# A change to a kernel

A Trainium2 kernel in raw Bass. Each change is traced through the code before it is run; then its result is given, and at the end why.

## The inputs

From the reference program:

~~~python
kernel_name = 'mk_recurrent_d2_jaxref_r8_86f47e'
~~~

The reference program's inputs, by name, type and shape:

~~~text
L0_attn_x: float32 [1, 2048, 128]
L0_attn_Wk: float32 [64, 128]
L0_attn_Wv: float32 [64, 128]
L0_attn_Wq: float32 [64, 128]
L0_attn_fast_alpha: float32 []
L0_attn_slow_alpha: float32 []
L0_attn_nm_w1: float32 [128, 64]
L0_attn_nm_b1: float32 [128]
L0_attn_nm_w2: float32 [64, 128]
L0_attn_nm_b2: float32 [64]
L0_attn_ir_w1: float32 [64, 128]
L0_attn_ir_b1: float32 [64]
L0_attn_ir_w2: float32 [1, 64]
L0_attn_ir_b2: float32 [1]
L0_attn_pw: float32 [3, 128]
L0_attn_Wo: float32 [128, 64]
L0_attn_norm_w: float32 [64]
L0_ffn_w1: float32 [8, 128, 352]
L0_ffn_w3: float32 [8, 128, 352]
L0_ffn_w2: float32 [8, 352, 128]
L1_attn_Wq: float32 [128, 128]
L1_attn_bq: float32 [128]
L1_attn_Wk: float32 [128, 128]
L1_attn_bk: float32 [128]
L1_attn_Wv: float32 [128, 128]
L1_attn_bv: float32 [128]
L1_attn_Wo: float32 [128, 128]
L1_attn_bo: float32 [128]
L1_attn_rel_bias: float32 [32, 16]
L1_attn_W1: float32 [128, 128]
L1_attn_b1: float32 [128]
L1_attn_W2: float32 [128, 128]
L1_attn_b2: float32 [128]
L1_ffn_w_up: float32 [512, 128]
L1_ffn_w_down: float32 [128, 512]
~~~

## The kernel

This version passes the check below. Parts that the changes do not touch are left out, as marked.

~~~python
import math
from contextlib import ExitStack
import concourse.bass as bass
from concourse import mybir
F32 = mybir.dt.float32
BF16 = mybir.dt.bfloat16
ALU = mybir.AluOpType
ACT = mybir.ActivationFunctionType
AX = mybir.AxisListType
P = 128
D = 128
DS = 64
T = 2048
NT = T // P
GT = 4
NG = NT // GT
GW = GT * P
FF = 352
FCH = [(0, 128), (128, 128), (256, 96)]
EPG = 2
ET = GT // EPG
KQV = 3 * DS + 3
LEVELS = 7
SURPRISE = float(math.log(0.7 / 0.3) * (1.0 + 1e-6))
NC = 16
DH = 8
# ... lines 27 to 31 left out
class Steps:
    def __init__(self, sem, names):
        self.sem, self.names, self.next = sem, names, 0
    def credit(self):
        return len(self.names)
    def now(self, name, turn):
        return (turn + 1) * len(self.names) + (self.names.index(name) + 1)
    def before(self, name, turn):
        return turn * len(self.names) + (self.names.index(name) + 1)
    def ends(self, name):
        assert self.names[self.next] == name, (name, self.names[self.next])
        self.next += 1
        return self.sem, 1
def hold(engine, held, sem, value):
    engine.wait_ge(sem, value)
    engine.sem_inc(held, 1)
def memory_and_ffn_phase(nc, ctx, sb, sem, banks, c, w, keep, state, nlast, x_dram, w1_dram, w3_dram, w2_dram):
    R4 = range(GT)
    xg = sb("xg", [P, GT, D], F32)
    stats = sb("stats", [P, GT, 6], F32)
    mv = sb("mv", [P, GT, 2], F32)
    rstd = sb("rstd", [P, GT], F32)
    xn = sb("xn", [P, GT, D], F32)
    xnT = sb("xnT", [P, GW], F32)
    kqv = sb("kqv", [P, GT, KQV], F32)
    sq = sb("sq", [P, GT, 2, DS], F32)
    ss = sb("ss", [P, GT, 2], F32)
    rn = sb("rn", [P, GT, 2], F32)
    kqn = sb("kqn", [P, GT, 2, DS], F32)
    qkp = sb("qkp", [P, GT, DS], F32)
    qk = sb("qk", [P, GT], F32)
    fm = sb("fm", [P, GW], F32)
    nmh = sb("nmh", [P, GW], F32)
    nuT = sb("nuT", [DS, GW], F32)
    uslow = sb("uslow", [P, GT], F32)
    pmax = sb("pmax", [P, GT], F32)
    psh = sb("psh", [P, GT, 3], F32)
    pex = sb("pex", [P, GT, 3], F32)
    psum_ = sb("psum_", [P, GT], F32)
    prec = sb("prec", [P, GT], F32)
    path = sb("path", [P, GT, 3], F32)
    w1e = sb("w1e", [P, EPG, FF], F32)
    w3e = sb("w3e", [P, EPG, FF], F32)
    w2e = sb("w2e", [P, EPG, len(FCH), D], F32)
    hsil = sb("hsil", [P, 2, ET * P], F32)
    hT = sb("hT", [P, EPG, len(FCH), ET * P], F32)
    gsil = sb("gsil", [P, GT, D], F32)
# ... lines 79 to 91 stand in the diff
    dsq = sb("dsq", [P, GT, DS], F32)
    err = sb("err", [P, GT], F32)
    uneu = sb("uneu", [P, GT], F32)
    udiag = sb("udiag", [P, GT, P], F32)
    na = sb("na", [DS, GW], F32)
    nb = sb("nb", [DS, GW], F32)
    nst = sb("nst", [DS, GW], F32)
    coef = sb("coef", [P, GT, 5], F32)
    ctmp = sb("ctmp", [P, GT, 2], F32)
    srcc = sb("srcc", [P, GT, 5, DS], F32)
    o = sb("o", [P, GT, DS], F32)
    osq = sb("osq", [P, GT, DS], F32)
    oss = sb("oss", [P, GT], F32)
    orn = sb("orn", [P, GT], F32)
    on = sb("on", [P, GT, DS], F32)
    oT = sb("oT", [DS, GW], F32)
    sg = sb("sg", [P, GT, D], F32)
    x1 = sb("x1", [P, GT, D], F32)
    xn1 = sb("xn1", [P, GT, D], F32)
    xn1T = sb("xn1T", [P, GW], F32)
    qkf = sb("qkf", [P, 2, GW], F32)
    r1 = sb("r1", [P, 2, GW], F32)
    qkparts = sb("qkparts", [P, 2, 3, GW], BF16)
    x_loaded = sem("x_loaded")
    parts_stored = sem("parts_stored")
# ... lines 117 to 141 stand in the diff
    block = ctx.enter_context(nc.Block())
    @block.sync
    def _(sp):
        sp.sem_inc(parts_stored, 64)
        with sp.Fori(0, NG) as g:
            sp.wait_ge(dve_s.sem, dve_was("x1", g))
            sp.dma_start(xg[:], x_dram[bass.ds(g * GT, GT)].rearrange("t p d -> p t d")).then_inc(x_loaded, 16)
            for e in range(EPG):
                sp.wait_ge(pe_s.sem, pe_was("down", g))
                sp.dma_start(w1e[:, e, :], w1_dram[bass.ds(g * EPG + e, 1)].rearrange("e p f -> p (e f)")).then_inc(w_loaded[e], 16)
                sp.dma_start(w3e[:, e, :], w3_dram[bass.ds(g * EPG + e, 1)].rearrange("e p f -> p (e f)")).then_inc(w_loaded[e], 16)
                sp.dma_start(w2e[:, e, 0:2, :], w2_dram[bass.ds(g * EPG + e, 1), 0:256, :]
                             .rearrange("e (c p) d -> p (e c) d", p=P)).then_inc(w_loaded[e], 16)
                sp.dma_start(w2e[0:96, e, 2, :], w2_dram[bass.ds(g * EPG + e, 1), 256:352, :]
                             .rearrange("e p d -> p (e d)")).then_inc(w_loaded[e], 16)
            sp.wait_ge(pool_s.sem, pool_at("lo", g))
# ... lines 158 to 162 left out
    def _(pe):
        mm, tr = nc.tensor.matmul, nc.tensor.transpose
        ident = c["ident"]
        pe.sem_inc(pe_s.sem, pe_s.credit())
        with pe.Fori(0, NG) as g:
            pe.wait_ge(dve_s.sem, dve_at("xn", g))
            for i in R4:
                ins = tr(b[0][:, i * P:(i + 1) * P], xn[:, i, :], ident[:])
            ins.then_inc(*pe_s.ends("xT"))
            pe.wait_ge(dve_s.sem, dve_at("xT", g))
            mm(b[6][:], w["fm"][:], xnT[:], start=True, stop=True).then_inc(*pe_s.ends("fm"))
            for h in range(2):
                for i in range(2):
                    n = 2 * h + i
                    ins = mm(b[1 + h][:, i * 256:i * 256 + KQV], xnT[:, n * P:(n + 1) * P], w["kqv"][:],
                             start=True, stop=True)
                ins.then_inc(*pe_s.ends(f"kqv{h}"))
            pe.wait_ge(act_s.sem, act_at("vT", g))
            mm(b[7][:], w["nm1"][:], fm[0:DS, :], start=True, stop=True).then_inc(*pe_s.ends("nmh"))
            pe.wait_ge(act_s.sem, act_at("hir", g))
            for i in R4:
                ins = mm(b[4][:, i:i + 1], fm[DS:P, i * P:(i + 1) * P], w["ir2"][DS:P, :], start=True, stop=True)
# ... lines 185 to 265 stand in the diff
            ins.then_inc(*pe_s.ends("ubc"))
            hold(pe, held, dve_s.sem, dve_at("nst", g))
            for i in R4:
                ins = tr(b[7][:, i * DS:(i + 1) * DS], nst[:, i * P:(i + 1) * P], ident[0:DS, 0:DS])
            ins.then_inc(*pe_s.ends("nsT"))
            hold(pe, held, dve_s.sem, dve_at("on", g))
            for i in R4:
                ins = tr(b[6][0:DS, i * P:(i + 1) * P], on[:, i, :], ident[:])
            ins.then_inc(*pe_s.ends("oT"))
            pe.wait_ge(act_s.sem, act_at("oT", g))
            for i in R4:
                ins = mm(b[7][:, i * P:(i + 1) * P], oT[:, i * P:(i + 1) * P], w["wo"][:], start=True, stop=True)
            ins.then_inc(*pe_s.ends("out"))
            pe.wait_ge(dve_s.sem, dve_at("xn1", g))
            for i in R4:
                ins = tr(b[0][:, i * P:(i + 1) * P], xn1[:, i, :], ident[:])
            ins.then_inc(*pe_s.ends("x1T"))
            pe.wait_ge(dve_s.sem, dve_at("x1T", g))
# ... lines 284 to 290 left out
    def _(dve):
        v = nc.vector
        dve.sem_inc(dve_s.sem, dve_s.credit())
        with dve.Fori(0, NG) as g:
            def own(name):
                dve.wait_ge(dve_s.sem, dve_at(name, g))
            dve.wait_ge(x_loaded, g * 16 + 16)
            for i in R4:
                ins = v.bn_stats(stats[:, i, :], xg[:, i, :])
            ins.then_inc(*dve_s.ends("stats"))
            hold(dve, held, dve_s.sem, dve_at("stats", g))
            for i in R4:
                ins = v.bn_aggr(mv[:, i, :], stats[:, i, :])
            ins.then_inc(*dve_s.ends("mv"))
            dve.wait_ge(pool_s.sem, pool_at("rstd", g))
            for i in R4:
                ins = v.tensor_scalar(xn[:, i, :], xg[:, i, :], mv[:, i, 0:1], rstd[:, i:i + 1], ALU.subtract, ALU.mult)
            ins.then_inc(*dve_s.ends("xn"))
            dve.wait_ge(pe_s.sem, pe_at("xT", g))
            v.tensor_copy(xnT[:], b[0][:]).then_inc(*dve_s.ends("xT"))
            for h in range(2):
                dve.wait_ge(pe_s.sem, pe_at(f"kqv{h}", g))
                v.tensor_copy(kqv[:, 2 * h:2 * h + 2, :], b[1 + h][:].rearrange("p (t f) -> p t f", t=2)[:, :, 0:KQV]).then_inc(*dve_s.ends(f"kqv{h}"))
            dve.wait_ge(pool_s.sem, pool_at("sq", g))
            v.tensor_reduce(ss[:], sq[:], AX.X, ALU.add).then_inc(*dve_s.ends("ss"))
            dve.wait_ge(pool_s.sem, pool_at("rn", g))
# ... lines 317 to 358 stand in the diff
            v.scalar_tensor_tensor(dif[:], psm[:], -0.5, kqv[:, :, 2 * DS:3 * DS], ALU.mult, ALU.add).then_inc(*dve_s.ends("dif"))
            dve.wait_ge(pool_s.sem, pool_at("dsq", g))
            v.tensor_reduce(err[:], dsq[:], AX.X, ALU.add).then_inc(*dve_s.ends("err"))
            own("err")
            v.tensor_scalar(uneu[:], err[:], SURPRISE, None, ALU.is_gt).then_inc(*dve_s.ends("uneu"))
            own("uneu")
            for i in R4:
                ins = v.tensor_scalar(udiag[:, i, :], c["ident"][:], uneu[:, i:i + 1], None, ALU.mult)
            ins.then_inc(*dve_s.ends("udiag"))
            dve.wait_ge(pe_s.sem, pe_at("ubc", g))
            v.tensor_scalar(na[:], b[6][0:DS, :], -0.1, 1.0, ALU.mult, ALU.add).then_inc(*dve_s.ends("na"))
            v.scalar_tensor_tensor(nb[:], b[6][0:DS, :], 0.1, nuT[:], ALU.mult, ALU.mult).then_inc(*dve_s.ends("nb"))
            own("nb")
            v.tensor_tensor_scan(nst[:], na[:], nb[:], nlast[:, 0:1], ALU.mult, ALU.add).then_inc(*dve_s.ends("nst"))
            own("nst")
            v.tensor_copy(nlast[:], nst[:, GW - 1:GW]).then_inc(*dve_s.ends("nlast"))
            dve.wait_ge(pool_s.sem, pool_at("srcc", g))
            v.tensor_reduce(o[:], srcc[:].rearrange("p t s d -> p t d s"), AX.X, ALU.add).then_inc(*dve_s.ends("o"))
            dve.wait_ge(pool_s.sem, pool_at("osq", g))
            v.tensor_reduce(oss[:], osq[:], AX.X, ALU.add).then_inc(*dve_s.ends("oss"))
            dve.wait_ge(pool_s.sem, pool_at("orn", g))
# ... lines 380 to 392 left out
            dve.wait_ge(pool_s.sem, pool_at("rstd1", g))
            v.tensor_copy(keep["x1"][:, bass.ds(g * GT, GT), :], x1[:])
            for i in R4:
                ins = v.tensor_scalar(xn1[:, i, :], x1[:, i, :], mv[:, i, 0:1], rstd[:, i:i + 1], ALU.subtract, ALU.mult)
            ins.then_inc(*dve_s.ends("xn1"))
            dve.wait_ge(pe_s.sem, pe_at("x1T", g))
            v.tensor_copy(xn1T[:], b[0][:]).then_inc(*dve_s.ends("x1T"))
            own("x1T")
            v.tensor_copy(keep["xn1"][:, bass.ds(g * GT, GT), :], xn1[:])
            dve.wait_ge(pe_s.sem, pe_at("v", g))
            v.tensor_tensor(keep["v"][:, bass.ds(g * (GT * NC), GT * NC), :].rearrange("p (t c) d -> p t (c d)", t=GT), b[4][:].rearrange("p (t d) -> p t d", d=D),
                            w["bv_row"][:].unsqueeze(1).broadcast_to((P, GT, D)), ALU.add).then_inc(*dve_s.ends("v"))
    @block.scalar
    def _(act):
        a = nc.scalar.activation
        act.sem_inc(act_s.sem, act_s.credit())
        with act.Fori(0, NG) as g:
            act.wait_ge(pe_s.sem, pe_at("fm", g))
            nc.scalar.copy(fm[0:DS, :], b[6][0:DS, :]).then_inc(*act_s.ends("vT"))
            a(fm[DS:P, :], b[6][DS:P, :], ACT.Gelu, bias=w["irb1"][DS:P, :]).then_inc(*act_s.ends("hir"))
            act.wait_ge(pe_s.sem, pe_at("nmh", g))
# ... lines 414 to 439 stand in the diff
            nc.scalar.mul(oT[:], b[6][0:DS, :], w["normw"][:, 0:1]).then_inc(*act_s.ends("oT"))
            for n, name in enumerate("qk"):
                act.wait_ge(pe_s.sem, pe_at(name, g))
                if n == 0:
                    act.wait_ge(pool_s.sem, pool_was("lo", g))
                a(qkf[:, n, :], b[1 + n][:], ACT.Identity, bias=w["l1b"][:, n:n + 1]).then_inc(*act_s.ends(name))
            act.wait_ge(pe_s.sem, pe_at("vT", g))
            a(keep["vT"][:, bass.ds(g * GW, GW)], b[3][:], ACT.Identity, bias=w["l1b"][:, 2:3]).then_inc(*act_s.ends("vT1"))
    @block.gpsimd
    def _(pool):
        p_ = nc.gpsimd
        pool.sem_inc(pool_s.sem, pool_s.credit())
        with pool.Fori(0, NG) as g:
            def own(name):
                hold(pool, held, pool_s.sem, pool_at(name, g))
            def power(name, out, in_, n):
                p_.tensor_tensor(out, in_, c["mhalf"][:, 0:n], ALU.pow).then_inc(*pool_s.ends(name))
            hold(pool, held, dve_s.sem, dve_at("mv", g))
            p_.tensor_scalar(rstd[:], mv[:, :, 1], 1e-5, None, ALU.add).then_inc(*pool_s.ends("ve"))
            own("ve")
            power("rstd", rstd[:], rstd[:], GT)
            hold(pool, held, dve_s.sem, dve_at("kqv1", g))
            kq = kqv[:, :, 0:2 * DS]
            p_.tensor_tensor(sq[:].rearrange("p t s d -> p t (s d)"), kq, kq, ALU.mult).then_inc(*pool_s.ends("sq"))
            hold(pool, held, dve_s.sem, dve_at("ss", g))
            p_.tensor_scalar(rn[:], ss[:], 1e-24, None, ALU.max).then_inc(*pool_s.ends("nc"))
            own("nc")
# ... lines 467 to 489 stand in the diff
            p_.tensor_tensor(ctmp[:, :, 0], path[:, :, 0], qk[:], ALU.mult)
            p_.tensor_tensor(ctmp[:, :, 1], path[:, :, 1], qk[:], ALU.mult).then_inc(*pool_s.ends("c0"))
            own("c0")
            p_.tensor_scalar(coef[:, :, 2], ctmp[:, :, 0], c["be"][:, 0:1], None, ALU.mult)
# ... lines 494 to 499 stand in the diff
                             coef[:].rearrange("p t s -> p (t s)").unsqueeze(2).broadcast_to((P, GT * 5, DS)), ALU.mult).then_inc(*pool_s.ends("srcc"))
            hold(pool, held, dve_s.sem, dve_at("o", g))
            p_.tensor_tensor(osq[:], o[:], o[:], ALU.mult).then_inc(*pool_s.ends("osq"))
            hold(pool, held, dve_s.sem, dve_at("oss", g))
            p_.tensor_scalar(orn[:], oss[:], 1.0 / DS, 1e-6, ALU.mult, ALU.add).then_inc(*pool_s.ends("ov"))
            own("ov")
            power("orn", orn[:], orn[:], GT)
            hold(pool, held, dve_s.sem, dve_at("mv1", g))
            p_.tensor_scalar(rstd[:], mv[:, :, 1], 1e-5, None, ALU.add).then_inc(*pool_s.ends("ve1"))
            own("ve1")
            power("rstd1", rstd[:], rstd[:], GT)
            hold(pool, held, act_s.sem, act_at("k", g))
            hold(pool, held, parts_stored, g * 64 + 64)
            parts = [qkparts[:, :, j, :] for j in range(3)]
            p_.tensor_copy(parts[0], qkf[:]).then_inc(*pool_s.ends("hi"))
            own("hi")
            p_.tensor_tensor(r1[:], qkf[:], parts[0], ALU.subtract).then_inc(*pool_s.ends("r1"))
# ... lines 517 to 522 left out
def attention_phase(nc, ctx, sb, sem, ps, c, keep):
    PAIRS = [(a, b) for a in range(3) for b in range(3)]
# ... lines 525 to 556 left out
    held, ready = sem("held"), sem("ones_set")
# ... lines 558 to 596 left out
    pe_s = Steps(sem("pe_b"), sum((pe_names(j) for j in JR), []))
    dve_s = Steps(sem("dve_b"), sum((dve_names(j) for j in JR), []))
    act_s = Steps(sem("act_b"), sum((act_names(j) for j in JR), []))
    pool_s = Steps(sem("pool_b"), [f"vh{j}" for j in JR])
# ... lines 601 to 607 left out
    def load_head(sp, n, j):
        for r, pair in enumerate(PAIRS):
            for side, buf in ((0, qb[j]), (1, kb[j])):
                src = keep["parts"][bass.ds(n, 1), side, pair[side]].rearrange("n (c d) t -> d (n c) t", d=DH)
# ... lines 612 to 618 left out
    def _(sp):
# ... lines 620 to 638 left out
    def _(pe):
        mm = nc.tensor.matmul
# ... lines 641 to 645 left out
            return nc.tensor.transpose(ps[0:NC, OB, 0:P], nmx[:], c["ident"][:])
# ... lines 647 to 687 left out
                        ins = nc.tensor.transpose(ps[:, OB + half, t * P:(t + 1) * P], oq[:, half, t * P:(t + 1) * P], c["ident"][:])
# ... lines 689 to 709 left out
    def _(act):
# ... lines 711 to 726 left out
    def _(dve):
# ... lines 728 to 795 left out
    def _(pool):
# ... lines 797 to 806 left out
def output_phase(nc, ctx, sb, sem, banks, c, w, keep, x_out, d):
    R4 = range(GT)
# ... lines 809 to 846 left out
    stats = sb("stats", [P, GT, 6], F32)
    mv = sb("mv", [P, GT, 2], F32)
    rstd = sb("rstd", [P, GT], F32)
    ab = sb("ab", [P, GT, D], F32)
    abT = sb("abT", [P, GW], F32)
    hT = sb("h2T", [P, GW], F32)
# ... lines 853 to 855 left out
    loaded, placed, once, tabled, bias_loaded, out_stored, held = (sem(x) for x in (
        "loaded", "placed", "once", "tabled", "bias_loaded", "out_stored", "held"))
    pe_s = Steps(sem("pe_c"), ["xT"] + [f"up{k}" for k in range(NF)] + ["ss", "down"] + [f"att{i}" for i in R4]
                 + ["wo", "abT", "h", "ff"])
    dve_s = Steps(sem("dve_c"), ["pad", "scan", "suf", "attc", "ssx", "rx", "xq", "xqT", "ss", "rd", "y", "y1", "stats", "mv",
                                 "ab", "abT", "y2", "y3", "stats2", "mv2", "s2", "sg", "res"])
    act_s = Steps(sem("act_c"), [f"g{k}" for k in range(NF)] + ["gate", "attT", "h"])
    pool_s = Steps(sem("pool_c"), ["xsq", "rx0", "rx1", "xb", "tm0"] + ["tm1"] + [f"gsq{k}" for k in range(NF)]
                   + ["rd0", "rd1", "tm2", "tm3", "rstd", "rstd2"])
# ... lines 865 to 870 left out
    def _(sp):
# ... lines 872 to 885 left out
    def _(pe):
        mm, tr = nc.tensor.matmul, nc.tensor.transpose
        ident = c["ident"]
# ... lines 889 to 942 left out
    def _(dve):
        v = nc.vector
        n = [0]
        def chain(ins):
            n[0] += 1
            ins.then_inc(tabled, 1)
            dve.wait_ge(tabled, n[0])
# ... lines 950 to 970 left out
        with dve.Fori(0, NG) as g:
            def own(name):
                dve.wait_ge(dve_s.sem, dve_s.now(name, g))
# ... lines 974 to 977 left out
                hold(dve, held, dve_s.sem, dve_s.now("stats" + suffix, g))
# ... lines 979 to 981 left out
                dve.wait_ge(pool_s.sem, pool_s.now("rstd" + suffix, g))
# ... lines 983 to 987 left out
            v.tensor_copy(vpad[:, :, FAR - 1:FAR - 1 + P], keep["vT"][:, bass.ds(g * GW, GW)].rearrange("p (t f) -> p t f", t=GT)).then_inc(*dve_s.ends("pad"))
# ... lines 989 to 1003 left out
            dve.wait_ge(pe_s.sem, pe_s.now("xT", g))
            v.tensor_copy(xqT[:], b[0][:]).then_inc(*dve_s.ends("xqT"))
            dve.wait_ge(pe_s.sem, pe_s.now("ss", g))
            v.tensor_copy(ssd[:], b[0][:, 0:4 * GT].rearrange("p (t a) -> p t a", a=4)[:, :, 0]).then_inc(*dve_s.ends("ss"))
# ... lines 1008 to 1030 left out
    def _(act):
# ... lines 1032 to 1037 left out
            act.wait_ge(pe_s.sem, pe_s.now("down", g))
# ... lines 1039 to 1047 left out
    def _(pool):
        p_ = nc.gpsimd
# ... lines 1050 to 1053 left out
        with pool.Fori(0, NG) as g:
            def own(name):
                hold(pool, held, pool_s.sem, pool_s.now(name, g))
# ... lines 1057 to 1078 left out
            hold(pool, held, dve_s.sem, dve_s.now("ss", g))
# ... lines 1080 to 1082 left out
            hold(pool, held, dve_s.sem, dve_s.now("mv", g))
# ... lines 1084 to 1097 left out
def constants_phase(nc, ctx, sb, sem, c, w, keep, state, nlast, d):
# ... lines 1099 to 1113 left out
    def _(sp):
# ... lines 1115 to 1117 left out
    def _(pool):
# ... lines 1119 to 1121 left out
    def _(dve):
        v = nc.vector
        n = [0]
        def chain(ins):
            n[0] += 1
            ins.then_inc(table_step, 1)
            dve.wait_ge(table_step, n[0])
# ... lines 1129 to 1133 left out
            chain(v.tensor_scalar(c["arow"][:, s, :], c["ones"][:], c["al"][:, s:s + 1], None, ALU.mult))
            chain(v.memset(pw[:, s, 0:1], 1.0))
            chain(v.tensor_tensor_scan(pw[:, s, 1:P + 1], c["arow"][:, s, :], scratch[:], 1.0, ALU.mult, ALU.add))
            chain(v.tensor_tensor_scan(toep[:, s, :], c["arow"][:, s, :], c["ident"][:], 0.0, ALU.mult, ALU.add))
            chain(v.tensor_scalar(c["kdc"][:, s:s + 1], toep[:, s, P - 1:P], c["be"][:, s:s + 1], None, ALU.mult))
            chain(v.tensor_tensor_reduce(scratch[:], pw[:, s, 0:P], c["ident"][:], -1.0, 0.0, ALU.mult, ALU.add, c["nega"][:, s:s + 1]))
            chain(v.memset(scratch[:], 0.0))
            chain(v.tensor_copy(c["aend"][:, s:s + 1], pw[:, s, P:P + 1]))
            chain(v.tensor_copy(c["arow"][:, s, :], pw[:, s, 0:P]))
            chain(v.memset(c["decay"][:, s, P:P + 1], 0.0))
            chain(v.tensor_scalar(c["decay"][:, s, P + 1:2 * P], toep[:, s, 0:P - 1], c["be"][:, s:s + 1], None, ALU.mult))
            chain(v.tensor_scalar(c["decay"][:, s, 0:P], c["decay"][:, s, P:2 * P], -1.0, None, ALU.mult))
        chain(v.memset(nlast[:], 0.0))
        chain(v.memset(state[:], 0.0))
def build(nc, d, out):
    with ExitStack() as whole:
# ... lines 1150 to 1152 left out
        sb, sem = allocators(whole)
        ps = whole.enter_context(nc.psum_tensor("ps", [P, 8, 512], F32))
        banks = [ps[:, i, :] for i in range(8)]
        keep = dict(x1=sb("x1_all", [P, NT, D], F32), xn1=sb("xn1_all", [P, NT, D], F32),
                    v=sb("v_all", [P, NT * NC, DH], F32), vT=sb("vT_all", [P, T], F32),
                    parts=nc.dram_tensor("qk_parts", (NT + 2, 2, 3, P, P), BF16).ap(), max_row=nc.dram_tensor("max_row", (3, T), BF16).ap(),
# ... lines 1159 to 1164 left out
        c = dict(ident=sb("ident", [P, P], F32), ones=sb("ones", [P, P], F32), al=sb("al", [P, 2], F32),
                 be=sb("be", [P, 2], F32), decay=sb("decay", [P, 2, 2 * P], F32), nega=sb("nega", [P, 2], F32),
                 kdc=sb("kdc", [P, 2], F32), arow=sb("arow", [P, 2, P], F32), aend=sb("aend", [P, 2], F32),
                 mhalf=sb("mhalf", [P, 8], F32))
        state = sb("state", [DS, 2, DS], F32)
# ... lines 1170 to 1179 left out
def kernel(**inputs):
# ... lines 1181 to 1186 left out
    arrays = {
# ... lines 1188 to 1200 left out
        "dim_mask": np.tile(np.eye(DH, dtype=np.float32), (NC, 1)),
# ... lines 1202 to 1209 left out
~~~

## The check

Each version is built for the chip and then run in the instruction-level simulator with its race detector on. The run must end, and the outputs must be finite and agree with the reference within bounds. A version can fail by a data race, a semaphore race, a deadlock, NaN or inf, wrong values, a read of memory that it has not written, or a refusal by the build. The simulator fills memory that was never written with NaN and refuses most reads of bytes that still belong to an earlier tile.

## Change 1, to the kernel above

~~~diff
--- before.py
+++ after.py
@@ -79,13 +79,13 @@
     x0 = sb("x0", [P, GT, 2, 2, DS], F32)
     kd = sb("kd", [P, GT, 2, DS], F32)
     kdt = sb("kdt", [P, GT, DS], F32)
-    kqT = sb("kqT", [DS, 2, P], F32)
-    aqT = sb("aqT", [DS, 2, P], F32)
-    np_ = sb("np_", [P, 2, 2, P], F32)
-    nt0 = sb("nt0", [P, 2, P], F32)
-    lv = sb("lv", [P, 2, 4, P], F32)
-    xs = sb("xs", [P, 2, 2, 2, DS], F32)
-    yT = sb("yT", [DS, 2, P], F32)
+    kqT = sb("kqT", [DS, GT, 2, P], F32)
+    aqT = sb("aqT", [DS, GT, 2, P], F32)
+    np_ = sb("np_", [P, GT, 2, 2, P], F32)
+    nt0 = sb("nt0", [P, 2, 2, P], F32)
+    lv = sb("lv", [P, 2, 2, 4, P], F32)
+    xs = sb("xs", [P, GT, 2, 2, 2, DS], F32)
+    yT = sb("yT", [DS, GT, 2, P], F32)
     src = sb("src", [P, GT, 5, DS], F32)
     psm = sb("psm", [P, GT, DS], F32)
     dif = sb("dif", [P, GT, DS], F32)
@@ -117,25 +117,44 @@
     held = sem("held")
     w_loaded = [sem("w_loaded0"), sem("w_loaded1")]
     FE = [(e, k) for e in range(EPG) for k in range(len(FCH))]
-    pe_s = Steps(sem("pe_a"), ["xT", "fm", "kqv0", "kqv1", "nmh", "z", "nu"]
-                 + [f"gu{e}{k}" for e, k in FE] + ["down"]
-                 + [f"{s}{i}" for i in R4 for s in ["kqT", "gp", "nT"] + [f"lev{k}_" for k in range(LEVELS)]
-                    + ["yT", "wp", "pred", "kd"]]
+    PAIRS = [(0, 1), (2, 3)]
+    def chain_names(kind, pair):
+        a, b = pair
+        return {"pe": [[f"yT{a}", f"yT{b}"], [f"wp{a}"], [f"pred{a}", f"kd{a}"], [f"wp{b}"], [f"pred{b}", f"kd{b}"]],
+                "dve": [[], [f"w{a}"], [f"sf{a}", f"ss{a}"], [f"w{b}"], [f"sf{b}", f"ss{b}"]],
+                "act": [[f"yT{a}", f"yT{b}"], [], [f"pred{a}"], [], [f"pred{b}"]]}[kind]
+    def pair_names(kind, p):
+        setup = {"pe": ["kqT", "gp", "nT"], "dve": ["np"], "act": ["kqT", "nt0"]}[kind]
+        names = []
+        for step in setup:
+            names += [f"{n}{i}" for i in PAIRS[p] for n in (["npf", "nps"] if step == "np" else [step])]
+        for k in range(LEVELS):
+            step = {"pe": f"lev{k}_", "dve": f"x{k}_", "act": f"lv{k+1}_"}[kind]
+            if kind != "act" or k < LEVELS - 1:
+                names += [f"{step}{i}" for i in PAIRS[p]]
+            if p == 0:
+                if k < len(FE):
+                    names.append({"pe": "gu", "dve": "h", "act": "sil"}[kind] + "%d%d" % FE[k])
+                elif kind != "dve":
+                    names.append({"pe": "down", "act": "g"}[kind])
+                names += {("dve", 0): ["qk", "pmax", "psh"], ("dve", 1): ["psum", "prec", "path"], ("act", 0): ["pex"]}.get((kind, k), [])
+            elif k < 5:
+                names += chain_names(kind, PAIRS[0])[k]
+        if p == 1:
+            names += sum(chain_names(kind, PAIRS[1]), [])
+        return names
+    pe_s = Steps(sem("pe_a"), ["xT", "fm", "kqv0", "kqv1", "nmh", "z", "nu"] + pair_names("pe", 0) + pair_names("pe", 1)
                  + ["ubc", "nsT", "oT", "out", "x1T", "q", "k", "vT", "v"])
-    dve_s = Steps(sem("dve_a"), ["stats", "mv", "xn", "xT", "kqv0", "kqv1", "ss", "kqn", "qk", "pmax", "psh",
-                                 "psum", "prec", "path", "u"]
-                  + [f"h{e}{k}" for e, k in FE]
-                  + [f"{s}{i}" for i in R4 for s in ["npf", "nps"] + [f"x{k}_" for k in range(LEVELS)] + ["w", "sf", "ss"]]
+    dve_s = Steps(sem("dve_a"), ["stats", "mv", "xn", "xT", "kqv0", "kqv1", "ss", "kqn", "u"] + pair_names("dve", 0) + pair_names("dve", 1)
                   + ["psm", "dif", "err", "uneu", "udiag", "na", "nb", "nst", "nlast", "o", "oss", "on", "sg", "x1"]
                   + ["stats1", "mv1", "xn1", "x1T", "v"])
-    act_s = Steps(sem("act_a"), ["vT", "hir", "nmh", "nu", "pex"]
-                  + [f"sil{e}{k}" for e, k in FE] + ["g"]
-                  + [f"{s}{i}" for i in R4 for s in ["kqT", "nt0"] + [f"lv{k}_" for k in range(1, LEVELS)] + ["yT", "pred"]]
+    act_s = Steps(sem("act_a"), ["vT", "hir", "nmh", "nu"] + pair_names("act", 0) + pair_names("act", 1)
                   + ["ns", "oT", "q", "k", "vT1"])
-    pool_s = Steps(sem("pool_a"), ["ve", "rstd", "sq", "nc", "rn", "qkp", "kdf", "x0", "kdt", "kds"]
+    pool_s = Steps(sem("pool_a"), ["ve", "rstd", "sq", "nc", "rn", "kdf", "x0", "qkp", "kdt", "kds"]
                    + [f"aq{i}" for i in R4]
-                   + ["dsq", "c0", "c1", "c2", "srcc", "osq", "ov", "orn", "ve1", "rstd1",
+                   + ["c0", "c1", "c2", "dsq", "srcc", "osq", "ov", "orn", "ve1", "rstd1",
                       "hi", "r1", "mid", "lo"])
+    power_bank, solution_bank = (banks[2], banks[6]), (banks[3], banks[7])
     pe_at, dve_at, act_at, pool_at = (s.now for s in (pe_s, dve_s, act_s, pool_s))
     pe_was, dve_was, act_was, pool_was = (s.before for s in (pe_s, dve_s, act_s, pool_s))
     b = banks
@@ -185,81 +204,105 @@
             ins.then_inc(*pe_s.ends("z"))
             pe.wait_ge(act_s.sem, act_at("nmh", g))
             mm(b[3][0:DS, :], w["nm2"][:], nmh[:], start=True, stop=True).then_inc(*pe_s.ends("nu"))
-            for n, (e, k) in enumerate(FE):
+            def expert_chunk(n):
+                e, k = FE[n]
                 f0, fn = FCH[k]
                 if k == 0:
                     pe.wait_ge(w_loaded[e], g * 64 + 64)
                 if n:
                     pe.wait_ge(dve_s.sem, dve_at("h%d%d" % FE[n - 1], g))
                 mv_x = xnT[:, e * ET * P:(e + 1) * ET * P]
-                mm(b[6][0:fn, 0:ET * P], w1e[:, e, f0:f0 + fn], mv_x, start=True, stop=True)
-                mm(b[7][0:fn, 0:ET * P], w3e[:, e, f0:f0 + fn], mv_x, start=True, stop=True).then_inc(*pe_s.ends(f"gu{e}{k}"))
-            pe.wait_ge(dve_s.sem, dve_at("h%d%d" % FE[-1], g))
-            for i in R4:
-                for k, (f0, fn) in enumerate(FCH):
-                    e = i // ET
-                    ins = mm(b[5][:, i * P:(i + 1) * P], hT[0:fn, e, k, (i % ET) * P:(i % ET + 1) * P],
-                             w2e[0:fn, e, k, :], start=(k == 0), stop=(k == len(FCH) - 1))
-            ins.then_inc(*pe_s.ends("down"))
-            for i in R4:
-                if i == 0:
-                    hold(pe, held, dve_s.sem, dve_at("kqn", g))
+                mm(b[0][0:fn, 0:ET * P], w1e[:, e, f0:f0 + fn], mv_x, start=True, stop=True)
+                mm(b[1][0:fn, 0:ET * P], w3e[:, e, f0:f0 + fn], mv_x, start=True, stop=True).then_inc(*pe_s.ends(f"gu{e}{k}"))
+            def experts_down():
+                pe.wait_ge(dve_s.sem, dve_at("h%d%d" % FE[-1], g))
+                for i in R4:
+                    for k, (f0, fn) in enumerate(FCH):
+                        e = i // ET
+                        ins = mm(b[5][:, i * P:(i + 1) * P], hT[0:fn, e, k, (i % ET) * P:(i % ET + 1) * P],
+                                 w2e[0:fn, e, k, :], start=(k == 0), stop=(k == len(FCH) - 1))
+                ins.then_inc(*pe_s.ends("down"))
+            def setup(pair):
+                for i in pair:
+                    if i < 2:
+                        hold(pe, held, dve_s.sem, dve_at("kqn", g))
+                        hold(pe, held, act_s.sem, act_at("nu", g))
+                    else:
+                        hold(pe, held, dve_s.sem, dve_at(f"x{LEVELS-1}_{i-2}", g))
+                    for s in range(2):
+                        ins = tr(solution_bank[i % 2][0:DS, s * P:(s + 1) * P], kqn[:, i, s, :], ident[:])
+                    ins.then_inc(*pe_s.ends(f"kqT{i}"))
+                for i in pair:
+                    pe.wait_ge(act_s.sem, act_at(f"kqT{i}", g))
+                    mm(power_bank[i % 2][:, 0:2 * P], kqT[:, i, 0, :], kqT[:, i].rearrange("p s t -> p (s t)"), start=True, stop=True).then_inc(*pe_s.ends(f"gp{i}"))
+                for i in pair:
+                    pe.wait_ge(dve_s.sem, dve_at(f"nps{i}", g))
+                    for s in range(2):
+                        ins = tr(power_bank[i % 2][:, s * P:(s + 1) * P], np_[:, i, s, 0, :], ident[:])
+                    ins.then_inc(*pe_s.ends(f"nT{i}"))
+            def level(i, k):
+                if k == 0:
+                    pe.wait_ge(act_s.sem, act_at(f"nt0{i}", g))
+                    pe.wait_ge(pool_s.sem, pool_at("x0", g))
+                    N = [np_[:, i, s, 0, :] for s in range(2)]
+                    NTr = [nt0[:, i % 2, s, :] for s in range(2)]
                 else:
-                    hold(pe, held, act_s.sem, act_at(f"yT{i-1}", g))
+                    pe.wait_ge(act_s.sem, act_at(f"lv{k}_{i}", g))
+                    pe.wait_ge(dve_s.sem, dve_at(f"x{k-1}_{i}", g))
+                    N = [lv[:, i % 2, k % 2, s, :] for s in range(2)]
+                    NTr = [lv[:, i % 2, k % 2, 2 + s, :] for s in range(2)]
+                out = power_bank[i % 2]
+                if k < LEVELS - 1:
+                    for s in range(2):
+                        mm(out[:, s * P:(s + 1) * P], NTr[s], N[s], start=True, stop=True)
+                    for s in range(2):
+                        mm(out[:, (2 + s) * P:(3 + s) * P], N[s], NTr[s], start=True, stop=True)
                 for s in range(2):
-                    ins = tr(b[0][0:DS, s * P:(s + 1) * P], kqn[:, i, s, :], ident[:])
-                ins.then_inc(*pe_s.ends(f"kqT{i}"))
-                pe.wait_ge(act_s.sem, act_at(f"kqT{i}", g))
-                mm(b[1][:, 0:2 * P], kqT[:, 0, :], kqT[:].rearrange("p s t -> p (s t)"), start=True, stop=True).then_inc(*pe_s.ends(f"gp{i}"))
-                pe.wait_ge(dve_s.sem, dve_at(f"nps{i}", g))
-                for s in range(2):
-                    ins = tr(b[2][:, s * P:(s + 1) * P], np_[:, s, 0, :], ident[:])
-                ins.then_inc(*pe_s.ends(f"nT{i}"))
+                    xin = (x0[:, i, s] if k == 0 else xs[:, i, k % 2, s]).rearrange("p a d -> p (a d)")
+                    ins = mm(solution_bank[i % 2][:, s * P:(s + 1) * P], N[s], xin, start=True, stop=True)
+                ins.then_inc(*pe_s.ends(f"lev{k}_{i}"))
+            def chain(pair, stage):
+                i = pair[(stage - 1) // 2]
+                if stage == 0:
+                    for i in pair:
+                        hold(pe, held, dve_s.sem, dve_at(f"x{LEVELS-1}_{i}", g))
+                        if i < 2:
+                            hold(pe, held, act_s.sem, act_at("g", g))
+                        for s in range(2):
+                            ins = tr(b[i % 2][0:DS, s * P:(s + 1) * P], xs[:, i, LEVELS % 2, s, 1, :], ident[:])
+                        ins.then_inc(*pe_s.ends(f"yT{i}"))
+                elif stage in (1, 3):
+                    pe.wait_ge(act_s.sem, act_at(f"yT{i}", g))
+                    if i == 0:
+                        pe.wait_ge(dve_s.sem, dve_was("ss3", g))
+                    else:
+                        pe.wait_ge(dve_s.sem, dve_at(f"ss{i-1}", g))
+                        pe.wait_ge(act_s.sem, act_at(f"pred{i-1}", g))
+                    for s in range(2):
+                        ins = mm(b[4][:, s * DS:(s + 1) * DS], yT[:, i, s, :], state[:, s, :], start=True, stop=True)
+                    ins.then_inc(*pe_s.ends(f"wp{i}"))
+                else:
+                    pe.wait_ge(dve_s.sem, dve_at(f"w{i}", g))
+                    pe.wait_ge(pool_s.sem, pool_at(f"aq{i}", g))
+                    for s in range(2):
+                        mm(b[4][:, s * DS:(s + 1) * DS], aqT[:, i, s, :], state[:, s, :], start=True, stop=False)
+                        ins = mm(b[4][:, s * DS:(s + 1) * DS], np_[:, i, s, 1, :], src[:, i, 2 + s, :], start=False, stop=True)
+                    ins.then_inc(*pe_s.ends(f"pred{i}"))
+                    pe.wait_ge(pool_s.sem, pool_at("kds", g))
+                    for s in range(2):
+                        ins = mm(b[5][0:DS, s * DS:(s + 1) * DS], kd[:, i, s, :], src[:, i, 2 + s, :], start=True, stop=True)
+                    ins.then_inc(*pe_s.ends(f"kd{i}"))
+            for p, pair in enumerate(PAIRS):
+                setup(pair)
                 for k in range(LEVELS):
-                    if k == 0:
-                        pe.wait_ge(act_s.sem, act_at(f"nt0{i}", g))
-                        pe.wait_ge(pool_s.sem, pool_at("x0", g))
-                        N = [np_[:, s, 0, :] for s in range(2)]
-                        NTr = [nt0[:, s, :] for s in range(2)]
-                    else:
-                        pe.wait_ge(act_s.sem, act_at(f"lv{k}_{i}", g))
-                        pe.wait_ge(dve_s.sem, dve_at(f"x{k-1}_{i}", g))
-                        N = [lv[:, k % 2, s, :] for s in range(2)]
-                        NTr = [lv[:, k % 2, 2 + s, :] for s in range(2)]
-                    for s in range(2):
-                        xin = (x0[:, i, s] if k == 0 else xs[:, k % 2, s]).rearrange("p a d -> p (a d)")
-                        ins = mm(b[3][:, s * P:(s + 1) * P], N[s], xin, start=True, stop=True)
-                    if k < LEVELS - 1:
-                        for s in range(2):
-                            mm(b[2][:, s * P:(s + 1) * P], NTr[s], N[s], start=True, stop=True)
-                        for s in range(2):
-                            ins = mm(b[2][:, (2 + s) * P:(3 + s) * P], N[s], NTr[s], start=True, stop=True)
-                    ins.then_inc(*pe_s.ends(f"lev{k}_{i}"))
-                hold(pe, held, dve_s.sem, dve_at(f"x{LEVELS-1}_{i}", g))
-                for s in range(2):
-                    ins = tr(b[0][0:DS, s * P:(s + 1) * P], xs[:, LEVELS % 2, s, 1, :], ident[:])
-                ins.then_inc(*pe_s.ends(f"yT{i}"))
-                pe.wait_ge(act_s.sem, act_at(f"yT{i}", g))
-                if i == 0:
-                    pe.wait_ge(dve_s.sem, dve_was("ss3", g))
-                else:
-                    pe.wait_ge(dve_s.sem, dve_at(f"ss{i-1}", g))
-                    pe.wait_ge(act_s.sem, act_at(f"pred{i-1}", g))
-                for s in range(2):
-                    ins = mm(b[4][:, s * DS:(s + 1) * DS], yT[:, s, :], state[:, s, :], start=True, stop=True)
-                ins.then_inc(*pe_s.ends(f"wp{i}"))
-                pe.wait_ge(dve_s.sem, dve_at(f"w{i}", g))
-                pe.wait_ge(pool_s.sem, pool_at(f"aq{i}", g))
-                for s in range(2):
-                    mm(b[4][:, s * DS:(s + 1) * DS], aqT[:, s, :], state[:, s, :], start=True, stop=False)
-                    ins = mm(b[4][:, s * DS:(s + 1) * DS], np_[:, s, 1, :], src[:, i, 2 + s, :], start=False, stop=True)
-                ins.then_inc(*pe_s.ends(f"pred{i}"))
-                pe.wait_ge(pool_s.sem, pool_at("kds", g))
-                if i == 0:
-                    pe.wait_ge(act_s.sem, act_at("g", g))
-                for s in range(2):
-                    ins = mm(b[5][0:DS, s * DS:(s + 1) * DS], kd[:, i, s, :], src[:, i, 2 + s, :], start=True, stop=True)
-                ins.then_inc(*pe_s.ends(f"kd{i}"))
+                    for i in pair:
+                        level(i, k)
+                    if p == 0:
+                        expert_chunk(k) if k < len(FE) else experts_down()
+                    elif k < 5:
+                        chain(PAIRS[0], k)
+            for stage in range(5):
+                chain(PAIRS[1], stage)
             pe.wait_ge(dve_s.sem, dve_at("udiag", g))
             for i in R4:
                 ins = mm(b[6][0:DS, i * P:(i + 1) * P], c["ones"][:, 0:DS], udiag[:, i, :], start=True, stop=True)
@@ -317,42 +360,62 @@
             v.tensor_tensor(kqn[:].rearrange("p t s d -> p (t s) d"),
                             kqv[:, :, 0:2 * DS].rearrange("p t (s d) -> p t s d", s=2),
                             rn[:].unsqueeze(3).broadcast_to((P, GT, 2, DS)), ALU.mult).then_inc(*dve_s.ends("kqn"))
-            dve.wait_ge(pool_s.sem, pool_at("qkp", g))
-            v.tensor_reduce(qk[:], qkp[:], AX.X, ALU.add).then_inc(*dve_s.ends("qk"))
-            logits = kqv[:, :, 3 * DS:]
-            v.tensor_reduce(pmax[:], logits, AX.X, ALU.max).then_inc(*dve_s.ends("pmax"))
-            own("pmax")
-            v.tensor_tensor(psh[:], logits, pmax[:].unsqueeze(2).broadcast_to((P, GT, 3)), ALU.subtract).then_inc(*dve_s.ends("psh"))
-            dve.wait_ge(act_s.sem, act_at("pex", g))
-            v.tensor_reduce(psum_[:], pex[:], AX.X, ALU.add).then_inc(*dve_s.ends("psum"))
-            own("psum")
-            v.reciprocal(prec[:], psum_[:]).then_inc(*dve_s.ends("prec"))
-            own("prec")
-            v.tensor_tensor(path[:], pex[:], prec[:].unsqueeze(2).broadcast_to((P, GT, 3)), ALU.mult).then_inc(*dve_s.ends("path"))
             dve.wait_ge(pe_s.sem, pe_at("z", g))
             v.tensor_scalar(uslow[:], b[4][:, 0:GT], w["irb2"][:, 0:1], 0.0, ALU.add, ALU.is_gt).then_inc(*dve_s.ends("u"))
-            for n, (e, k) in enumerate(FE):
-                fn = FCH[k][1]
-                dve.wait_ge(act_s.sem, act_at(f"sil{e}{k}", g))
-                v.tensor_tensor(hT[0:fn, e, k, :], b[7][0:fn, 0:ET * P], hsil[0:fn, n % 2, :], ALU.mult).then_inc(*dve_s.ends(f"h{e}{k}"))
-            for i in R4:
-                dve.wait_ge(pe_s.sem, pe_at(f"gp{i}", g))
-                gp = b[1][:, 0:2 * P]
-                v.tensor_tensor(np_[:, 0].rearrange("p a t -> p (a t)"), gp, c["decay"][:, 0, :], ALU.mult).then_inc(*dve_s.ends(f"npf{i}"))
-                v.scalar_tensor_tensor(np_[:, 1].rearrange("p a t -> p (a t)"), gp, uslow[:, i:i + 1], c["decay"][:, 1, :],
-                                       ALU.mult, ALU.mult).then_inc(*dve_s.ends(f"nps{i}"))
+            def path_logits():
+                dve.wait_ge(pool_s.sem, pool_at("qkp", g))
+                v.tensor_reduce(qk[:], qkp[:], AX.X, ALU.add).then_inc(*dve_s.ends("qk"))
+                logits = kqv[:, :, 3 * DS:]
+                v.tensor_reduce(pmax[:], logits, AX.X, ALU.max).then_inc(*dve_s.ends("pmax"))
+                own("pmax")
+                v.tensor_tensor(psh[:], logits, pmax[:].unsqueeze(2).broadcast_to((P, GT, 3)), ALU.subtract).then_inc(*dve_s.ends("psh"))
+            def path_weights():
+                dve.wait_ge(act_s.sem, act_at("pex", g))
+                v.tensor_reduce(psum_[:], pex[:], AX.X, ALU.add).then_inc(*dve_s.ends("psum"))
+                own("psum")
+                v.reciprocal(prec[:], psum_[:]).then_inc(*dve_s.ends("prec"))
+                own("prec")
+                v.tensor_tensor(path[:], pex[:], prec[:].unsqueeze(2).broadcast_to((P, GT, 3)), ALU.mult).then_inc(*dve_s.ends("path"))
+            def chain(pair, stage):
+                i = pair[(stage - 1) // 2]
+                if stage in (1, 3):
+                    dve.wait_ge(pe_s.sem, pe_at(f"wp{i}", g))
+                    v.tensor_tensor(src[:, i, 2:4, :], b[4][:, 0:2 * DS].rearrange("p (s d) -> p s d", s=2),
+                                    xs[:, i, LEVELS % 2, :, 0, :], ALU.add).then_inc(*dve_s.ends(f"w{i}"))
+                elif stage:
+                    dve.wait_ge(pe_s.sem, pe_at(f"kd{i}", g))
+                    for s in range(2):
+                        v.scalar_tensor_tensor(state[:, s, :], state[:, s, :], c["aend"][0:DS, s:s + 1],
+                                               b[5][0:DS, s * DS:(s + 1) * DS], ALU.mult, ALU.add).then_inc(*dve_s.ends(f"{'sf' if s == 0 else 'ss'}{i}"))
+            for p, pair in enumerate(PAIRS):
+                for i in pair:
+                    dve.wait_ge(pe_s.sem, pe_at(f"gp{i}", g))
+                    if i == 0:
+                        own("u")
+                    gp = power_bank[i % 2][:, 0:2 * P]
+                    v.tensor_tensor(np_[:, i, 0].rearrange("p a t -> p (a t)"), gp, c["decay"][:, 0, :], ALU.mult).then_inc(*dve_s.ends(f"npf{i}"))
+                    v.scalar_tensor_tensor(np_[:, i, 1].rearrange("p a t -> p (a t)"), gp, uslow[:, i:i + 1], c["decay"][:, 1, :],
+                                           ALU.mult, ALU.mult).then_inc(*dve_s.ends(f"nps{i}"))
                 for k in range(LEVELS):
-                    dve.wait_ge(pe_s.sem, pe_at(f"lev{k}_{i}", g))
-                    xin = (x0[:, i] if k == 0 else xs[:, k % 2]).rearrange("p s a d -> p (s a d)")
-                    v.tensor_tensor(xs[:, (k + 1) % 2].rearrange("p s a d -> p (s a d)"), b[3][:, 0:2 * P], xin,
-                                    ALU.add).then_inc(*dve_s.ends(f"x{k}_{i}"))
-                dve.wait_ge(pe_s.sem, pe_at(f"wp{i}", g))
-                v.tensor_tensor(src[:, i, 2:4, :], b[4][:, 0:2 * DS].rearrange("p (s d) -> p s d", s=2),
-                                xs[:, LEVELS % 2, :, 0, :], ALU.add).then_inc(*dve_s.ends(f"w{i}"))
-                dve.wait_ge(pe_s.sem, pe_at(f"kd{i}", g))
-                for s in range(2):
-                    v.scalar_tensor_tensor(state[:, s, :], state[:, s, :], c["aend"][0:DS, s:s + 1],
-                                           b[5][0:DS, s * DS:(s + 1) * DS], ALU.mult, ALU.add).then_inc(*dve_s.ends(f"{'sf' if s == 0 else 'ss'}{i}"))
+                    for i in pair:
+                        dve.wait_ge(pe_s.sem, pe_at(f"lev{k}_{i}", g))
+                        xin = (x0[:, i] if k == 0 else xs[:, i, k % 2]).rearrange("p s a d -> p (s a d)")
+                        v.tensor_tensor(xs[:, i, (k + 1) % 2].rearrange("p s a d -> p (s a d)"), solution_bank[i % 2][:, 0:2 * P], xin,
+                                        ALU.add).then_inc(*dve_s.ends(f"x{k}_{i}"))
+                    if p == 0:
+                        if k < len(FE):
+                            e, q = FE[k]
+                            fn = FCH[q][1]
+                            dve.wait_ge(act_s.sem, act_at(f"sil{e}{q}", g))
+                            v.tensor_tensor(hT[0:fn, e, q, :], b[1][0:fn, 0:ET * P], hsil[0:fn, k % 2, :], ALU.mult).then_inc(*dve_s.ends(f"h{e}{q}"))
+                        if k == 0:
+                            path_logits()
+                        if k == 1:
+                            path_weights()
+                    elif k < 5:
+                        chain(PAIRS[0], k)
+            for stage in range(5):
+                chain(PAIRS[1], stage)
             dve.wait_ge(act_s.sem, act_at("pred3", g))
             v.tensor_tensor(psm[:], src[:, :, 0, :], src[:, :, 1, :], ALU.add).then_inc(*dve_s.ends("psm"))
             own("psm")
@@ -414,26 +477,45 @@
             a(nmh[:], b[7][:], ACT.Gelu, bias=w["nmb1"][:]).then_inc(*act_s.ends("nmh"))
             act.wait_ge(pe_s.sem, pe_at("nu", g))
             a(nuT[:], b[3][0:DS, :], ACT.Identity, bias=w["nmb2"][:]).then_inc(*act_s.ends("nu"))
-            act.wait_ge(dve_s.sem, dve_at("psh", g))
-            a(pex[:], psh[:], ACT.Exp).then_inc(*act_s.ends("pex"))
-            for n, (e, k) in enumerate(FE):
+            def expert_chunk(n):
+                e, k = FE[n]
                 fn = FCH[k][1]
                 act.wait_ge(pe_s.sem, pe_at(f"gu{e}{k}", g))
-                a(hsil[0:fn, n % 2, :], b[6][0:fn, 0:ET * P], ACT.Silu).then_inc(*act_s.ends(f"sil{e}{k}"))
-            act.wait_ge(pe_s.sem, pe_at("down", g))
-            a(gsil[:].rearrange("p t d -> p (t d)"), b[5][:], ACT.Silu).then_inc(*act_s.ends("g"))
-            for i in R4:
-                act.wait_ge(pe_s.sem, pe_at(f"kqT{i}", g))
-                nc.scalar.copy(kqT[:].rearrange("p s t -> p (s t)"), b[0][0:DS, 0:2 * P]).then_inc(*act_s.ends(f"kqT{i}"))
-                act.wait_ge(pe_s.sem, pe_at(f"nT{i}", g))
-                nc.scalar.copy(nt0[:].rearrange("p s t -> p (s t)"), b[2][:, 0:2 * P]).then_inc(*act_s.ends(f"nt0{i}"))
-                for k in range(1, LEVELS):
-                    act.wait_ge(pe_s.sem, pe_at(f"lev{k-1}_{i}", g))
-                    nc.scalar.copy(lv[:, k % 2].rearrange("p a t -> p (a t)"), b[2][:]).then_inc(*act_s.ends(f"lv{k}_{i}"))
-                act.wait_ge(pe_s.sem, pe_at(f"yT{i}", g))
-                nc.scalar.copy(yT[:].rearrange("p s t -> p (s t)"), b[0][0:DS, 0:2 * P]).then_inc(*act_s.ends(f"yT{i}"))
-                act.wait_ge(pe_s.sem, pe_at(f"pred{i}", g))
-                nc.scalar.copy(src[:, i, 0:2, :], b[4][:, 0:2 * DS].rearrange("p (s d) -> p s d", s=2)).then_inc(*act_s.ends(f"pred{i}"))
+                a(hsil[0:fn, n % 2, :], b[0][0:fn, 0:ET * P], ACT.Silu).then_inc(*act_s.ends(f"sil{e}{k}"))
+            def chain(pair, stage):
+                i = pair[(stage - 1) // 2]
+                if stage == 0:
+                    for i in pair:
+                        act.wait_ge(pe_s.sem, pe_at(f"yT{i}", g))
+                        nc.scalar.copy(yT[:, i].rearrange("p s t -> p (s t)"), b[i % 2][0:DS, 0:2 * P]).then_inc(*act_s.ends(f"yT{i}"))
+                elif stage in (2, 4):
+                    act.wait_ge(pe_s.sem, pe_at(f"pred{i}", g))
+                    nc.scalar.copy(src[:, i, 0:2, :], b[4][:, 0:2 * DS].rearrange("p (s d) -> p s d", s=2)).then_inc(*act_s.ends(f"pred{i}"))
+            for p, pair in enumerate(PAIRS):
+                for i in pair:
+                    act.wait_ge(pe_s.sem, pe_at(f"kqT{i}", g))
+                    nc.scalar.copy(kqT[:, i].rearrange("p s t -> p (s t)"), solution_bank[i % 2][0:DS, 0:2 * P]).then_inc(*act_s.ends(f"kqT{i}"))
+                for i in pair:
+                    act.wait_ge(pe_s.sem, pe_at(f"nT{i}", g))
+                    nc.scalar.copy(nt0[:, i % 2].rearrange("p s t -> p (s t)"), power_bank[i % 2][:, 0:2 * P]).then_inc(*act_s.ends(f"nt0{i}"))
+                for k in range(LEVELS):
+                    if k < LEVELS - 1:
+                        for i in pair:
+                            act.wait_ge(pe_s.sem, pe_at(f"lev{k}_{i}", g))
+                            nc.scalar.copy(lv[:, i % 2, (k + 1) % 2].rearrange("p a t -> p (a t)"), power_bank[i % 2][:]).then_inc(*act_s.ends(f"lv{k+1}_{i}"))
+                    if p == 0:
+                        if k < len(FE):
+                            expert_chunk(k)
+                        else:
+                            act.wait_ge(pe_s.sem, pe_at("down", g))
+                            a(gsil[:].rearrange("p t d -> p (t d)"), b[5][:], ACT.Silu).then_inc(*act_s.ends("g"))
+                        if k == 0:
+                            act.wait_ge(dve_s.sem, dve_at("psh", g))
+                            a(pex[:], psh[:], ACT.Exp).then_inc(*act_s.ends("pex"))
+                    elif k < 5:
+                        chain(PAIRS[0], k)
+            for stage in range(5):
+                chain(PAIRS[1], stage)
             act.wait_ge(pe_s.sem, pe_at("nsT", g))
             nc.scalar.copy(src[:, :, 4, :], b[7][:, 0:GT * DS].rearrange("p (t d) -> p t d", t=GT)).then_inc(*act_s.ends("ns"))
             act.wait_ge(pe_s.sem, pe_at("oT", g))
@@ -467,23 +549,20 @@
             power("rn", rn[:].rearrange("p t s -> p (t s)"), rn[:].rearrange("p t s -> p (t s)"), 2 * GT)
             hold(pool, held, dve_s.sem, dve_at("kqn", g))
             kn, qn = kqn[:, :, 0, :], kqn[:, :, 1, :]
-            p_.tensor_tensor(qkp[:], kn, qn, ALU.mult).then_inc(*pool_s.ends("qkp"))
             p_.tensor_scalar(kd[:, :, 0, :], kn, c["kdc"][:, 0:1], None, ALU.mult).then_inc(*pool_s.ends("kdf"))
             for s in range(2):
                 p_.tensor_copy(x0[:, :, s, 0, :], kqv[:, :, 2 * DS:3 * DS])
                 ins = p_.tensor_scalar(x0[:, :, s, 1, :], kn, c["nega"][:, s:s + 1], None, ALU.mult)
             ins.then_inc(*pool_s.ends("x0"))
+            p_.tensor_tensor(qkp[:], kn, qn, ALU.mult).then_inc(*pool_s.ends("qkp"))
             p_.tensor_scalar(kdt[:], kn, c["kdc"][:, 1:2], None, ALU.mult).then_inc(*pool_s.ends("kdt"))
             hold(pool, held, dve_s.sem, dve_at("u", g))
             own("kdt")
             p_.tensor_tensor(kd[:, :, 1, :], kdt[:], uslow[:].unsqueeze(2).broadcast_to((P, GT, DS)), ALU.mult).then_inc(*pool_s.ends("kds"))
             for i in R4:
                 hold(pool, held, act_s.sem, act_at(f"kqT{i}", g))
-                if i:
-                    hold(pool, held, pe_s.sem, pe_at(f"pred{i-1}", g))
-                p_.tensor_tensor(aqT[:], kqT[:, 1, :].unsqueeze(1).broadcast_to((DS, 2, P)), c["arow"][0:DS], ALU.mult).then_inc(*pool_s.ends(f"aq{i}"))
-            hold(pool, held, dve_s.sem, dve_at("dif", g))
-            p_.tensor_tensor(dsq[:], dif[:], dif[:], ALU.mult).then_inc(*pool_s.ends("dsq"))
+                p_.tensor_tensor(aqT[:, i], kqT[:, i, 1, :].unsqueeze(1).broadcast_to((DS, 2, P)), c["arow"][0:DS], ALU.mult).then_inc(*pool_s.ends(f"aq{i}"))
+            hold(pool, held, dve_s.sem, dve_at("path", g))
             for s in range(2):
                 p_.tensor_scalar(coef[:, :, s], path[:, :, s], c["al"][:, s:s + 1], None, ALU.mult)
             p_.tensor_copy(coef[:, :, 4], path[:, :, 2])
@@ -494,6 +573,8 @@
             p_.tensor_scalar(coef[:, :, 3], ctmp[:, :, 1], c["be"][:, 1:2], None, ALU.mult).then_inc(*pool_s.ends("c1"))
             own("c1")
             p_.tensor_tensor(coef[:, :, 3], coef[:, :, 3], uslow[:], ALU.mult).then_inc(*pool_s.ends("c2"))
+            hold(pool, held, dve_s.sem, dve_at("dif", g))
+            p_.tensor_tensor(dsq[:], dif[:], dif[:], ALU.mult).then_inc(*pool_s.ends("dsq"))
             hold(pool, held, act_s.sem, act_at("ns", g))
             own("c2")
             p_.tensor_tensor(srcc[:].rearrange("p t s d -> p (t s) d"), src[:].rearrange("p t s d -> p (t s) d"),
~~~

### Trace

1. Hunks in order.
 (a) kqT, aqT, np_, xs and yT gain a GT axis; nt0 and lv gain a parity axis.
 (b) The `Steps` lists for pe_a, dve_a, act_a and pool_a are rebuilt from `pair_names` and `chain_names`. `power_bank` becomes banks 2 and 6, `solution_bank` banks 3 and 7.
 (c) PE: chunks are processed in pairs. Expert matmuls move from b[6]/b[7] to b[0]/b[1], yT goes to b[0]/b[1], and power matmuls now precede the solution matmuls.
 (d) DVE: path work and expert products are interleaved, and `own("u")` is added.
 (e) ACT: the same interleave.
 (f) Pool: qkp moves after x0, the wait on `pred{i-1}` goes, and coef work moves ahead of dsq.

2. Space. Growth in bytes: kqT 3072, aqT 3072, np_ 6144, nt0 1024, lv 4096, xs 6144, yT 3072, 26 KiB in all. The visible buffers of this phase sum to about 132 KiB, the four visible keep arrays to 32 KiB, and c to about 5 KiB. The Trainium skill's SBUF page gives about 208 KiB usable. Weights are partly unprinted, but the margin is wide.

3. Does `ends` assert? PE, pair 0: code gives kqT0,kqT1,gp0,gp1,nT0,nT1, then lev0_0,lev0_1,gu00, and so on to lev6_0,lev6_1,down. `pair_names("pe",0)` gives that list, since FE has 6 entries and k=6 takes `down`. Pair 1: lev0_2,lev0_3,yT0,yT1; lev1,wp0; lev2,pred0,kd0; lev3,wp1; lev4,pred1,kd1; lev5; lev6; then the second chain. In `chain`, stages 0 to 4 give indices -1,0,0,1,1, so stage 2 uses pair[0] and stage 4 pair[1]; they agree.
 DVE: npf0,nps0,npf1,nps1,x0_0,x0_1,h00,qk,pmax,psh,x1_0,x1_1,h01,psum,prec,path; k=6 adds only x6_0,x6_1. ACT: kqT0,kqT1,nt00,nt01,lv1_0,lv1_1,sil00,pex, with g at k=6 and no lv7. Pool: kdf,x0,qkp,kdt,kds,aq0..3,c0,c1,c2,dsq,srcc. All match the code's order.

4. Shapes. `np_[:, i, 0]` is [P,2,P], flattened to 256 against `decay[:, 0, :]` of 256. `lv[:, i % 2, (k + 1) % 2]` is [P,4,P], 512 columns, one bank. `xs[:, i, slot]` is [P,2,2,DS], 256 columns. `xs[:, i, 1, s, 1, :]` is [128,64] and transposes to [64,128]. `aqT[:, i]` is [DS,2,P] against arow[0:DS]. Every DVE instruction shown has at most one PSUM input, and Pool has none.

5. Does setup for pair 0 overwrite unread banks? kqT0 goes to b3, last holding nu; kqT1 to b7, last holding nmh. `hold(pe, held, act_s.sem, act_at("nu", g))` covers both reads, and also ACT's earlier reads of b6. gp0 goes to b2, last kqv1, read before `kqn`, which is held. nT0 rewrites b2 after `nps0`. Level 0 waits `nt0{i}` for the power bank, and the gp step had waited `kqT{i}` for the solution bank.

6. Levels, k=1, i=0: PE waits lv1_0 (b2 read by ACT) and x0_0 (b3 read by DVE), reads lv slot 1 and xs slot 1. ACT writes lv2 to slot 0 after lev1_0. Middle, k=3: lv slot 1, whose next overwrite is lv5 after lev4. Last, k=6: no power write, solution only, and DVE writes xs slot 1, the `LEVELS % 2` slot the chain reads. The increment sits on the last solution matmul; TensorE matmuls complete in program order per the Trainium skill's TensorE page, so ACT's read of the earlier power columns is covered. DVE's own read of xs[k%2] after writing it is ordered through lev{k}, since PE waited x{k-1}.

7. Each start=True clears a bank's bits. Could that lose a partial sum? In pred, the start/stop=False pair for s=0 ends before s=1 starts; down's three-term groups also run one after another in b5. No group is open across another's start in the same bank.

8. Experts in b0/b1. gu00 follows the hold on kqn, so xT and kqv0 are already read. gu01 waits h00, which itself waited sil00, so both banks are free; hsil alternates under the same wait. `experts_down` waits h12 and writes b5.

9. Pair 1 setup: kqT2 waits x6_0, so b3 is free; gp2 in b2 follows lev6_0, which waited lv6_0. Do pair-1 writes clobber what chain 0 still needs? np_, xs, yT, kqT and aqT are per chunk; nt0 and lv are parity-shared, but their pair-0 readers are PE levels completed before nT2 and lev0_2. They survive.

10. Chain. yT0/yT1 hold x6 and act `g`; b0 and b1 were drained by sil12 and h12, and `g` also releases b5 for kd0. yT2 overwrites b0 after wp0 waited act yT0; yT3 overwrites b1 after wp1's wait. In b4, z was read by u, which precedes nps0; wp1 waits ss0 and pred0, wp2 waits ss1 and pred1. pred{i} waits w{i}. kd{i} rewrites b5 after ss{i-1}. State is updated only after kd{i}, past both of its PE reads.

11. Could the interleave deadlock? ACT's pex needs psh, which needs h00 and qkp; h00 needs sil00, which ACT issues before pex, and Pool reaches qkp without any pair step. PE lev3_2 needs lv3_2 and x2_2, each issued before ACT pred0 and DVE ss0. PE wp1 needs ss0, which needs kd0, already issued. pred0 needs aq0, which Pool issues before it stops for kqT2; aq2 needs only PE setup 1, earlier in PE order. Act g precedes kqT2 in ACT order and needs only down. No cycle appears.

12. The removed Pool wait on `pred{i-1}`: aqT is now per chunk, so its only earlier reader is the last turn's pred{i}. Pool holds act kqT{i} of this turn, which waited PE kqT{i}, after that pred. Conversely, ACT overwriting kqT{i} next turn is covered because PE pred{i} waited aq{i}.

13. Pool coef now holds `path`, which follows qk and u on DVE, so all three are written. Reuse of coef is ordered after the last srcc, because DVE `o` waited it before this turn's mv. dsq still holds dif. srcc holds ns and is behind dif, so src slots 2 and 3 are complete. nps0 reads uslow after `own("u")`, which closes the same-engine stale read that the Trainium skill's VectorE page warns of.

14. Tail: ubc in b6 follows lv6_3 (waited by lev6_3); nsT in b7 follows x6_3 (held at yT3); x1T's b0 and the later b1 uses follow act yT2 and yT3, waited in wp2 and wp3. The q/k/vT lines are left out, but PE has already consumed the new readers of b1, b2 and b3.

15. Weighing: no fault followed through. The riskiest new access is the reuse of b0/b1 by yT while experts drain; it is closed by `dve_at("h%d%d" % FE[-1], g)` before down, and b5 by `act_at("g", g)`. The forecast is a pass, with residual doubt over unprinted lines.

Verdict before the run: it passes the check (chance of passing: 88 in 100).

### Result

The version passed the check.

## Why change 1 passed

A near version failed with a data race:

~~~text
RaceCondition: Single-core race (core 0)
READ(uslow) without proper synchronization with prior op WRITE(uslow) which is DVE instruction #48, but this READ is only synchronized with DVE instructions through #47.
Prior Instruction I-947 : DVE TensorScalarPtr wait:S[pe_a]>=R[DVE_tmp_944] out=[dt.float32@uslow_set:[[4, 128], [1, 4]]] in=[dt.float32@ps_set+2048:[[4096, 128], [1, 4]], dt.float32@b_ir2_set:[[1, 128], [1, 1]], 0] op0=AluOpType.add reverse0=False op1=AluOpType.is_gt reverse1=False apply_transpose=False is_tensor_scalar_addr=False is_scalar_tensor_tensor=False is_tensor_tensor_scan=False negate_second_output=False  update:S[dve_a]++1
[cut]
~~~

From that version to this one:

~~~diff
--- before.py
+++ after.py
@@ -391,4 +391,6 @@
                 for i in pair:
                     dve.wait_ge(pe_s.sem, pe_at(f"gp{i}", g))
+                    if i == 0:
+                        own("u")
                     gp = power_bank[i % 2][:, 0:2 * P]
                     v.tensor_tensor(np_[:, i, 0].rearrange("p a t -> p (a t)"), gp, c["decay"][:, 0, :], ALU.mult).then_inc(*dve_s.ends(f"npf{i}"))
~~~

It most easily breaks at the `scalar_tensor_tensor` that writes `nps0`: it takes `uslow[:, i:i + 1]` as its pointer scalar, and `uslow` was written by the `u` instruction on the same engine.

In the kernel before the change, DVE waited `gp0`. PE had reached `gp0` only after `pe.wait_ge(dve_s.sem, dve_at("h%d%d" % FE[-1], g))`, a DVE step after `u`, so the PE wait carried the order. The change moves the expert work into the level loop. PE setup for pair 0 now holds only `kqn` and act `nu`, then act `kqT0`; `kqn` comes before `u`, so `gp0` no longer proves that `u` finished.

`own("u")` under `if i == 0` restores the order, and later chunks follow it. The near version lacks just these two lines, and its message says the read is ordered only through DVE #47 while `u` is #48. The message names the writer and a read of `uslow`; the reader's line is cut, but the added wait is DVE's own, and the other printed readers, Pool's `kds` and `c2`, come after holds on `u` and `path`, which leaves `nps0` as the first unordered reader.

The rule comes from the message: a same-engine read on DVE needs proper synchronization with its writer, such as a wait or an explicit drain covering it. The VectorE page of the Trainium skill likewise denies that the DRAIN makes such reads safe, but it reports that one intervening DVE op removes the stale read, and `npf0` intervenes here. The chip's behaviour without the wait is not run.

The trace in hindsight. The forecast was right. Step 13 decided it, with "nps0 reads uslow after `own("u")`". It did not show that the expert move had removed the old ordering through `h12`.

Step 1(b) is false for pool_a: its list is only reordered, with `qkp` and `dsq` moved, and uses neither `pair_names` nor `chain_names`. Step 2 is false in "c to about 5 KiB": the printed c arrays sum to 4168 bytes, about 4.1 KiB; the margin is unaffected. Step 13 is inexact in "closes the same-engine stale read that the Trainium skill's VectorE page warns of": the page's measured case is two consecutive ops, and `npf0` stands between `u` and `nps0`.

Step 15 ranked b0/b1 reuse as riskiest; the one near run shown broke at `uslow` instead. Step 14's q/k/vT part and step 2's weights rested on left-out lines; the pass settles both for the check, and settles step 11's deadlock doubt there too.

To carry over. When work is moved out from between a Vector write and a later Vector read of the same buffer, check whether a wait in that work, through another engine, was what ordered the pair, and whether an own-semaphore wait replaces it.
